# A change to a kernel

A Trainium2 kernel in Tile for eight cores. Each change is traced through the code before it is run; then its result is given, and at the end why.

## The reference

~~~python
import numpy as np
import jax
import jax.numpy as jnp
def _softmax(x, axis=-1):
    return jax.nn.softmax(x, axis=axis)
def _gelu(x):
    return jax.nn.gelu(x, approximate=True)
def _silu(x):
    return jax.nn.silu(x)
def _sigmoid(x):
    return jax.nn.sigmoid(x)
def _layernorm(x, axis=-1, eps=1e-05):
    m = jnp.mean(x, axis=axis, keepdims=True)
    v = jnp.var(x, axis=axis, keepdims=True)
    return (x - m) / jnp.sqrt(v + eps)
def _scatter_add(tgt, idx, src, axis=0):
    return tgt.at[idx].add(src)
def _segment_sum(src, seg, n):
    return jax.ops.segment_sum(src, seg, n)
kernel_name = 'mk_adaln_ffn_d1_seqx_r4_4272a4'
def setup_float32(seed: int=0):
    np.random.seed(seed)
    _w = jnp.asarray
    def _rec_inputs():
        import jax
        import jax.numpy as jnp
        _rk = jax.random.key(0)
        x = -0.000125 + 0.9999 * jax.random.normal(jax.random.fold_in(_rk, 1), (128, 64, 1024), jnp.float32)
        _lenS = 64 - jax.random.randint(jax.random.fold_in(_rk, 7), (128,), 0, max(1, 64 // 4) + 1, jnp.int32)
        _lenS2 = 64 - jax.random.randint(jax.random.fold_in(_rk, 8), (128,), 0, max(1, 64 // 4) + 1, jnp.int32)
        cond_128 = 0.0061147 + 1.02565 * jax.random.normal(jax.random.fold_in(_rk, 11), (128, 128), jnp.float32)
        return (x, cond_128)
    x, cond_128 = _rec_inputs()
    def _L0_cond_setup():
        import jax, jax.numpy as jnp
        import numpy as np
        K = 8
        T = 1.0
        D_EMBD = 128
        IN_C = 64
        OUT_C = 64
        BS = 32
        H = 1024
        HID = 128
        key = jax.random.key(0)
        ks = jax.random.split(key, 10)
        s = lambda fan_in: 1.0 / np.sqrt(fan_in)
        return {'x': jax.random.normal(ks[0], (BS, IN_C, H), dtype=jnp.float32), 'embedding': jax.random.normal(ks[1], (BS, D_EMBD), dtype=jnp.float32), 'W0': jax.random.normal(ks[2], (D_EMBD, HID), dtype=jnp.float32) * s(D_EMBD), 'b0': jnp.zeros((HID,), dtype=jnp.float32), 'W1': jax.random.normal(ks[3], (HID, HID), dtype=jnp.float32) * s(HID), 'b1': jnp.zeros((HID,), dtype=jnp.float32), 'W2': jax.random.normal(ks[4], (HID, K), dtype=jnp.float32) * s(HID), 'b2': jnp.zeros((K,), dtype=jnp.float32), 'weight': jax.random.normal(ks[5], (K, OUT_C, IN_C, 1), dtype=jnp.float32) * s(IN_C), 'bias_k': jax.random.normal(ks[6], (K, OUT_C), dtype=jnp.float32) * 0.1}
    _L0_cond_all = _L0_cond_setup()
    _L0_cond_in = {k: v for k, v in _L0_cond_all.items() if k in ('W0', 'b0', 'W1', 'b1', 'W2', 'b2', 'weight', 'bias_k')}
    del _L0_cond_all
    def _L0_ffn_setup():
        import jax, jax.numpy as jnp
        import numpy as np
        K_TOP = 8
        key = jax.random.key(0)
        k1, k2, k3 = jax.random.split(key, 3)
        B, S, H, E = (4, 1024, 1024, 64)
        hidden_states = jax.random.normal(k1, (B, S, H), dtype=jnp.float32)
        router_weight = jax.random.normal(k2, (E, H), dtype=jnp.float32)
        router_bias = jnp.zeros((E,), dtype=jnp.float32)
        expert_bias = jax.random.normal(k3, (E, H), dtype=jnp.float32) * 0.1
        return {'hidden_states': hidden_states, 'router_weight': router_weight, 'router_bias': router_bias, 'expert_bias': expert_bias}
    _L0_ffn_all = _L0_ffn_setup()
    _L0_ffn_in = {k: v for k, v in _L0_ffn_all.items() if k in ('router_weight', 'router_bias', 'expert_bias')}
    del _L0_ffn_all
    return {'x': x, 'cond_128': cond_128, 'L0_cond_W0': _L0_cond_in['W0'], 'L0_cond_b0': _L0_cond_in['b0'], 'L0_cond_W1': _L0_cond_in['W1'], 'L0_cond_b1': _L0_cond_in['b1'], 'L0_cond_W2': _L0_cond_in['W2'], 'L0_cond_b2': _L0_cond_in['b2'], 'L0_cond_weight': _L0_cond_in['weight'], 'L0_cond_bias_k': _L0_cond_in['bias_k'], 'L0_ffn_router_weight': _L0_ffn_in['router_weight'], 'L0_ffn_router_bias': _L0_ffn_in['router_bias'], 'L0_ffn_expert_bias': _L0_ffn_in['expert_bias']}
def reference_float32(x, cond_128, L0_cond_W0, L0_cond_b0, L0_cond_W1, L0_cond_b1, L0_cond_W2, L0_cond_b2, L0_cond_weight, L0_cond_bias_k, L0_ffn_router_weight, L0_ffn_router_bias, L0_ffn_expert_bias):
    import jax
    import jax.numpy as jnp
    def _L0_cond_ref(x, embedding, W0, b0, W1, b1, W2, b2, weight, bias_k):
        import jax, jax.numpy as jnp
        import numpy as np
        K = 8
        T = 1.0
        D_EMBD = 128
        IN_C = 64
        OUT_C = 64
        BS = 32
        H = 1024
        HID = 128
        h = jax.nn.gelu(embedding @ W0 + b0, approximate=False)
        h = jax.nn.gelu(h @ W1 + b1, approximate=False)
        att = jax.nn.softmax((h @ W2 + b2) / T, axis=-1)
        agg_w = jnp.einsum('bk,koi->boi', att, weight[..., 0])
        agg_b = att @ bias_k
        out = jnp.einsum('boi,bih->boh', agg_w, x) + agg_b[:, :, None]
        return out
    def _L0_ffn_ref(hidden_states, router_weight, router_bias, expert_bias):
        import jax, jax.numpy as jnp
        import numpy as np
        K_TOP = 8
        B, S, H = hidden_states.shape
        E = router_weight.shape[0]
        T = B * S
        flat = hidden_states.reshape(T, H)
        logits = jnp.einsum('th,eh->te', flat, router_weight) + router_bias
        scores = jax.nn.softmax(logits, axis=-1)
        topk_w, topk_idx = jax.lax.top_k(scores, K_TOP)
        w_sum = topk_w.sum(axis=-1, keepdims=True)
        w_dense = jnp.zeros((T, E), dtype=scores.dtype).at[jnp.arange(T)[:, None], topk_idx].add(topk_w)
        bias_mix = jnp.einsum('te,eh->th', w_dense, expert_bias)
        out = flat * w_sum + bias_mix
        return out.reshape(B, S, H)
    x = x + _L0_ffn_ref(_L0_cond_ref(x, cond_128, L0_cond_W0, L0_cond_b0, L0_cond_W1, L0_cond_b1, L0_cond_W2, L0_cond_b2, L0_cond_weight, L0_cond_bias_k), L0_ffn_router_weight, L0_ffn_router_bias, L0_ffn_expert_bias)
    return x
_drawn_inputs = setup_float32
def setup_float32(seed=0):
    import zlib
    import numpy as np
    out = dict(_drawn_inputs(seed))
    spreads = {'L0_cond_b0': (0.0, 0.524),
     'L0_cond_b1': (0.0, 0.291),
     'L0_cond_b2': (0.0, 0.278),
     'L0_ffn_router_bias': (0.0, 2.0)}
    factors = {}
    for name, (base, spread) in spreads.items():
        noise = np.random.default_rng([zlib.crc32(name.encode()), seed]).standard_normal(out[name].shape)
        drawn = base * np.exp(spread * noise) if base else spread * noise
        out[name] = jnp.asarray(drawn.astype(out[name].dtype))
    for name, factor in factors.items():
        out[name] = (out[name] * factor).astype(out[name].dtype)
    return out
def setup_inputs():
    return {k: jnp.asarray(v).astype(jnp.bfloat16) for k, v in setup_float32(0).items()}
def reference(**inputs):
    out = reference_float32(**{k: v.astype(jnp.float32) for k, v in inputs.items()})
    return jax.tree.map(lambda v: v.astype(jnp.bfloat16), out)
~~~

## The kernel

This version passes the check below.

~~~python
from concourse import bass, mybir
from concourse.libnrt import PhysicalAddress, get_dma_mask_from_physical, logical_to_physical_core_id
BF16 = mybir.dt.bfloat16
F32 = mybir.dt.float32
AF = mybir.ActivationFunctionType
OP = mybir.AluOpType
X = mybir.AxisListType.X
R = 8
T = 8
def input_shard_spec():
    ax = ("core_a", "core_b", "hbm")
    return {"x": (ax, None, None), "cond_128": (ax, None)}
def kernel(tc, ins, outs):
    nc = tc.nc
    PE, DVE, ACT, POOL, SP = nc.tensor, nc.vector, nc.scalar, nc.gpsimd, nc.sync
    out = outs[0]
    xr = ins["x"][:, :, :].rearrange("(t b) i h -> t (b i) h", b=2)
    outr = out[:, :, :].rearrange("(r t b) i h -> r t (b i) h", r=R, b=2)
    from contextlib import ExitStack
    with ExitStack() as es:
        cp = es.enter_context(tc.sbuf_pool(name="cp", bufs=1))
        wk = es.enter_context(tc.sbuf_pool(name="wk", bufs=2))
        ps_t = es.enter_context(tc.psum_pool(name="ps_t", bufs=2))
        ps_s = es.enter_context(tc.psum_pool(name="ps_s", bufs=4))
        ps_o = es.enter_context(tc.psum_pool(name="ps_o", bufs=2))
        recv = [[cp.tile([128, 1024], BF16, name=f"recv{t}_{r}") for r in range(1, R)] for t in range(T)]
        xt = [cp.tile([128, 1024], BF16, name=f"xt{t}") for t in range(T)]
        ot = [cp.tile([128, 1024], BF16, name=f"ot{t}") for t in range(T)]
        cond = cp.tile([16, 128], BF16, name="cond")
        W0 = cp.tile([128, 128], BF16, name="W0")
        W1 = cp.tile([128, 128], BF16, name="W1")
        W2 = cp.tile([128, 8], BF16, name="W2")
        b0 = cp.tile([1, 128], BF16, name="b0")
        b1 = cp.tile([1, 128], BF16, name="b1")
        b2 = cp.tile([1, 8], BF16, name="b2")
        WK = cp.tile([128, 4, 64], BF16, name="WK")
        bk = cp.tile([8, 64], BF16, name="bk")
        rb = cp.tile([1, 64], BF16, name="rb")
        Rn = cp.tile([64, 1024], BF16, name="Rn")
        EB = cp.tile([65, 1024], BF16, name="EB")
        ident = cp.tile([128, 128], BF16, name="ident")
        delta = cp.tile([128, 16], BF16, name="delta")
        onesm = cp.tile([128, 128], BF16, name="onesm")
        ATbd = cp.tile([128, T, 2, 16, 4], BF16, name="ATbd")
        row = lambda ap: ap.rearrange("(z p) -> z p", z=1)
        ET = mybir.EngineType
        def sm(shape, dt=F32):
            return ps_s.tile(shape, dt, name="sm", tag="sm")
        def wt(shape, name, dt=F32):
            return wk.tile(shape, dt, name=name, tag=name)
        def x_half(t, g):
            pT = ps_t.tile([128, 4, 128], BF16, name="pT", tag="pT")
            for c in range(4):
                PE.transpose(pT[:, c, :], xt[t][:, (4 * g + c) * 128:(4 * g + c + 1) * 128], ident[:])
            return pT
        def x_router(xT, lo, hi, pX):
            for c in range(lo, hi):
                PE.matmul(pX[:], xT[:, c, :], RT[:, c, :], start=(c == 0), stop=(c == 7))
        def mix(t):
            pO = [ps_o.tile([128, 512], F32, name="pO", tag="pO") for h in range(2)]
            for h in range(2):
                PE.matmul(pO[h][:], AT2(t), xt[t][:, 512 * h:512 * h + 512], start=True, stop=False)
            return pO
        def AT2(t):
            return ATbd[:, t].rearrange("p a o g -> p (a o g)")
        es.enter_context(tc.manual_schedule(engines={ET.PE, ET.DVE, ET.Activation, ET.SP, ET.Pool}))
        if True:
            POOL.dma_start(out=b0[:], in_=row(ins["L0_cond_b0"][:]))
            POOL.dma_start(out=b1[:], in_=row(ins["L0_cond_b1"][:]))
            DVE.memset(onesm[:], 1.0)
            DVE.memset(ident[:], 1.0)
            POOL.affine_select(ident[:], ident[:], [[-1, 128]], OP.is_equal, 0.0, base=0, channel_multiplier=1)
            POOL.dma_start(out=b2[:], in_=row(ins["L0_cond_b2"][:]))
            POOL.dma_start(out=bk[:], in_=ins["L0_cond_bias_k"][:, :])
            POOL.dma_start(out=rb[:], in_=row(ins["L0_ffn_router_bias"][:]))
            nc.scalar.preload_act_table(AF.Gelu)
            SP.dma_start(out=cond[:], in_=ins["cond_128"][:, :])
            SP.dma_start(out=W0[:], in_=ins["L0_cond_W0"][:, :])
            SP.dma_start(out=W1[:], in_=ins["L0_cond_W1"][:, :])
            SP.dma_start(out=W2[:], in_=ins["L0_cond_W2"][:, :])
            SP.dma_start(out=Rn[:], in_=ins["L0_ffn_router_weight"][:, :])
            for h in range(2):
                SP.dma_start(out=xt[0][:, 512 * h:512 * h + 512], in_=xr[0][:, 512 * h:512 * h + 512])
            SP.dma_start(
                out=WK[:], in_=ins["L0_cond_weight"][:, :, :, :].rearrange("k (o g) i z -> (k o) g (i z)", g=4))
            SP.dma_start(out=xt[1][:], in_=xr[1])
            SP.dma_start(out=EB[0:64, :], in_=ins["L0_ffn_expert_bias"][:, :])
            for t in range(2, T):
                SP.dma_start(out=xt[t][:], in_=xr[t])
            DVE.memset(ATbd[:], 0.0)
            DVE.memset(EB[64:65, :], 1.0)
            DVE.tensor_reduce(delta[:], ident[:].rearrange("p (k o) -> p o k", k=8), X, OP.max)
            spare = ps_o.tile([128, 512], F32, name="pO", tag="pO")
            def busy(n):
                for _ in range(n):
                    PE.matmul(spare[:, 0:128], onesm[:], onesm[:], start=True, stop=True)
            busy(16)
            pc = sm([128, 16], BF16)
            PE.transpose(pc[:], cond[:], ident[0:16, 0:16])
            condT = cp.tile([128, 16], BF16, name="condT")
            DVE.tensor_copy(condT[:], pc[:])
            busy(2)
            p1 = sm([128, 16])
            PE.matmul(p1[:], b0[:], onesm[0:1, 0:16], start=True, stop=False)
            PE.matmul(p1[:], W0[:], condT[:], start=False, stop=True)
            h1 = cp.tile([128, 16], BF16, name="h1")
            ACT.activation(h1[:], p1[:], AF.Gelu)
            p2 = sm([128, 16])
            busy(3)
            PE.matmul(p2[:], W1[:], h1[:], start=True, stop=False)
            PE.matmul(p2[:], b1[:], onesm[0:1, 0:16], start=False, stop=True)
            h2 = cp.tile([128, 16], BF16, name="h2")
            ACT.activation(h2[:], p2[:], AF.Gelu)
            nc.scalar.preload_act_table(AF.Exp)
            busy(3)
            p3 = sm([16, 8])
            PE.matmul(p3[:], h2[:], W2[:], start=True, stop=False)
            PE.matmul(p3[:], onesm[0:1, 0:16], b2[:], start=False, stop=True)
            am = cp.tile([16, 1], F32, name="am")
            DVE.tensor_reduce(am[:], p3[:], X, OP.max, negate=True)
            RT = cp.tile([128, 8, 64], BF16, name="RT")
            pR = sm([128, 8, 64], BF16)
            for c in range(8):
                PE.transpose(pR[:, c], Rn[:, c * 128:(c + 1) * 128], ident[0:64, 0:64])
            DVE.tensor_copy(RT[:], pR[:])
            ae = cp.tile([16, 8], F32, name="ae")
            asum = cp.tile([16, 1], F32, name="asum")
            ACT.activation(ae[:], p3[:], AF.Exp, bias=am[:, 0:1], accum_out=asum[:])
            xT = wt([128, 8, 128], "xT", BF16)
            pTa = x_half(0, 0)
            ACT.copy(xT[:, 0:4], pTa[:])
            pTb = x_half(0, 1)
            ar = cp.tile([16, 1], F32, name="ar")
            DVE.reciprocal(ar[:], asum[:])
            attr = cp.tile([16, 8, 16], BF16, name="attr")
            DVE.tensor_scalar(attr[:], ae[:].unsqueeze(2).to_broadcast([16, 8, 16]), ar[:, 0:1], None, OP.mult)
            DVE.tensor_copy(xT[:, 4:8], pTb[:])
            pS = sm([T, 64])
            def row_sums(lo, hi):
                for c in range(lo, hi):
                    PE.matmul(pS[:], onesm[:, 0:T], RT[:, c], start=(c == 0), stop=(c == 7))
            row_sums(0, 4)
            pB = sm([128, 16])
            PE.matmul(pB[:], attr[:].rearrange("p k o -> p (k o)"), ident[0:16, 0:16], start=True, stop=True)
            pK = sm([8, 16])
            PE.matmul(pK[:], attr[:, :, 0], ident[0:16, 0:16], start=True, stop=True)
            row_sums(4, 8)
            pX = sm([128, 64])
            x_router(xT, 0, 4, pX)
            rs8 = cp.tile([T, 64], BF16, name="rs8")
            attD = cp.tile([128, 2, T, 16], BF16, name="attD")
            def spread(lo, hi):
                DVE.tensor_tensor(
                    attD[:, :, lo:hi], delta[:].unsqueeze(1).unsqueeze(1).to_broadcast([128, 2, hi - lo, 16]),
                    pB[:].rearrange("p (t a) -> p a t", a=2)[:, :, lo:hi].unsqueeze(3).to_broadcast(
                        [128, 2, hi - lo, 16]), OP.mult)
            def experts(lo, hi):
                pA = [sm([128, 4, hi - lo, 16]) for a in range(2)]
                for a in range(2):
                    for g in range(4):
                        PE.matmul(
                            pA[a][64 * a:64 * a + 64, g], WK[:, g], attD[:, a, lo:hi], start=True, stop=True)
                return pA
            def experts_out(pA, lo, hi, ev):
                for a in range(2):
                    h = slice(64 * a, 64 * a + 64)
                    ev[a](ATbd[h, lo:hi, a], pA[a][h].rearrange("p g t o -> p t o g"))
            spread(0, 1)
            attK = cp.tile([8, 2, T], BF16, name="attK")
            ACT.copy(attK[:], pK[:].rearrange("p (t a) -> p a t", a=2))
            ACT.copy(rs8[:], pS[:])
            spread(1, T)
            pA = experts(0, 1)
            x_router(xT, 4, 8, pX)
            pG = ps_t.tile([T, 2, 64], F32, name="pT", tag="pT")
            for a in range(2):
                PE.matmul(pG[:, a], attK[:, a], bk[:], start=True, stop=True)
            experts_out(pA, 0, 1, (ACT.copy, DVE.tensor_copy))
            xR = wt([128, 64], "xR", BF16)
            DVE.tensor_copy(xR[:], pX[:])
            brow = cp.tile([T, 128], BF16, name="brow")
            ACT.copy(brow[:], pG[:].rearrange("p a o -> p (a o)"))
            pL = sm([128, 64])
            pL2 = sm([128, 64])
            for q in (pL, pL2):
                PE.matmul(q[:], onesm[0:1, :], rb[:], start=True, stop=False)
                PE.matmul(q[:], brow[0:1, :], rs8[0:1, :], start=False, stop=False)
            for q in (pL, pL2):
                PE.matmul(q[:], AT2(0), xR[:], start=False, stop=True)
            sel = cp.tile([T, T, 64], BF16, name="sel")
            POOL.tensor_tensor(
                sel[:], rs8[:].unsqueeze(1).to_broadcast([T, T, 64]),
                ident[0:T, 0:T].unsqueeze(2).to_broadcast([T, T, 64]), OP.mult)
            for t in range(T):
                nxt = t + 1 < T
                pO = mix(t)
                pW = sm([65, 128])
                PE.matmul(pW[64:65, :], ident[0:T, t:t + 1], brow[:], start=True, stop=True)
                if t == 0:
                    L, L2 = pL, pL2
                else:
                    L = L2 = wt([128, 64], "L")
                    DVE.tensor_copy(L[:], pL[:])
                nm = wt([128, 1], "nm")
                DVE.tensor_reduce(nm[:], L[:], X, OP.max, negate=True)
                m8 = wt([128, 8], "m8")
                DVE.max(m8[:], L[:])
                p = wt([128, 64], "p")
                s = wt([128, 1], "s")
                ACT.activation(p[:], L2[:], AF.Exp, bias=nm[:, 0:1], accum_out=s[:])
                p8 = wt([128, 8], "p8")
                s8 = wt([128, 1], "s8")
                ACT.activation(p8[:], m8[:], AF.Exp, bias=nm[:, 0:1], accum_out=s8[:])
                if nxt:
                    xT = wt([128, 8, 128], "xT", BF16)
                    pT = x_half(t + 1, 0)
                    ACT.copy(xT[:, 0:4], pT[:])
                lr = wt([128, 64], "lr")
                DVE.match_replace(lr[:], m8[:], L[:], -3.0e38)
                msk = wt([128, 64], "msk")
                DVE.tensor_tensor(msk[:], L[:], lr[:], OP.not_equal)
                r8 = wt([128, 1], "r8")
                DVE.reciprocal(r8[:], s8[:])
                wq = wt([128, 64], "wq", BF16)
                DVE.scalar_tensor_tensor(wq[:], p[:], r8[:, 0:1], msk[:], OP.mult, OP.mult)
                rs = wt([128, 1], "rs")
                DVE.reciprocal(rs[:], s[:])
                ws = wt([128, 1], "ws")
                DVE.tensor_tensor(ws[:], s8[:], rs[:], OP.mult)
                PE.matmul(pW[0:64, :], wq[:], ident[:], start=True, stop=True)
                wT = wt([65, 128], "wT", BF16)
                DVE.tensor_copy(wT[:], pW[:])
                for h in range(2):
                    sl = slice(512 * h, 512 * h + 512)
                    PE.matmul(pO[h][:], wT[:], EB[:, sl], start=False, stop=True)
                    if t == 0 and h == 1:
                        y = wt([128, 512], "y", BF16)
                        ACT.activation(y[:], pO[h][:], AF.Copy, scale=ws[:, 0:1])
                        DVE.tensor_tensor(ot[t][:, sl], y[:], xt[t][:, sl], OP.add)
                    else:
                        DVE.scalar_tensor_tensor(ot[t][:, sl], pO[h][:], ws[:, 0:1], xt[t][:, sl], OP.mult, OP.add)
                if nxt:
                    pT = x_half(t + 1, 1)
                    ACT.copy(xT[:, 4:8], pT[:])
                if t == 0:
                    pA = experts(1, T)
                    experts_out(pA, 1, T, (ACT.copy, DVE.tensor_copy))
                if nxt:
                    pX = sm([128, 64])
                    x_router(xT, 0, 8, pX)
                    xR = wt([128, 64], "xR", BF16)
                    ACT.copy(xR[:], pX[:])
                    pL = sm([128, 64])
                    PE.matmul(pL[:], onesm[0:1, :], rb[:], start=True, stop=False)
                    PE.matmul(pL[:], brow[:], sel[:, t + 1], start=False, stop=False)
                    PE.matmul(pL[:], AT2(t + 1), xR[:], start=False, stop=True)
        halves = [(0, 512), (512, 1024)]
        whole = [(0, 1024)]
        def cut(t, i):
            return halves if t == 0 and i < 2 else whole
        shared = {0: [[i] for i in range(7)], 1: [[0], [1], [2], [3, 4], [5, 6]], 2: [[0, 1], [2, 3], [4, 5, 6]],
                  3: [[0, 1, 2], [3, 4, 5, 6]], 4: [[0, 1, 2, 3], [4, 5, 6]]}
        sem_of, n_sems = {}, 0
        for t in range(T):
            for grp in shared.get(t, [list(range(7))]):
                for piece in range(len(cut(t, grp[0]))):
                    for i in grp:
                        sem_of[t, i, piece] = n_sems
                    n_sems += 1
        with tc.collective(
            replica_groups=[list(range(R))], shared_outs=[r[:] for rr in recv for r in rr], sems=n_sems,
        ) as cc:
            for arm in tc.SwitchCoreId([mybir.EngineType.Pool, mybir.EngineType.SP], n=256):
                lg = arm.logical
                rank = lg % R
                par = arm.node_id_4 & 1
                root = PhysicalAddress.from_phys(logical_to_physical_core_id(lg - rank, par, trn_type="TRN2"))
                def mask_of(r):
                    src = logical_to_physical_core_id(lg - rank + r, par, trn_type="TRN2")
                    return get_dma_mask_from_physical(src, root.phys)
                near = [r for r in range(1, R) if mask_of(r) == 0xFFFF]
                far = [r for r in range(1, R) if r not in near]
                order = near[:2] + far[:3] + near[2:] + far[3:]
                if rank == 0:
                    cc.wait_entry_barrier(synchronizes=[])
                    for t in range(T):
                        for lo, hi in halves if t == 0 else whole:
                            SP.dma_start(out=outr[0, t][:, lo:hi], in_=ot[t][:, lo:hi])
                        for grp in shared.get(t, [list(range(7))]):
                            for piece, (lo, hi) in enumerate(cut(t, grp[0])):
                                cc.wait_inc(
                                    cc.sems[sem_of[t, grp[0], piece]],
                                    sum(bin(mask_of(order[i])).count("1") for i in grp),
                                    acquire=[recv[t][order[i] - 1][:, lo:hi] for i in grp])
                                for i in grp:
                                    r = order[i]
                                    SP.dma_start(out=outr[r, t][:, lo:hi], in_=recv[t][r - 1][:, lo:hi])
                else:
                    i = order.index(rank)
                    for t in range(T):
                        for piece, (lo, hi) in enumerate(cut(t, i)):
                            cc.remote_dma(
                                recv[t][rank - 1][:, lo:hi], ot[t][:, lo:hi],
                                remote_sem=cc.sems[sem_of[t, i, piece]],
                                pid=root.pnc, routing_id=root.rid, dma_engine_mask=mask_of(rank),
                            )
~~~

## The check

Each version is built for the chip and then run in the instruction-level simulator with its race detector on. The run must end, and the outputs must be finite and agree with the reference within bounds. A version can fail by a data race, a semaphore race, a deadlock, NaN or inf, wrong values, a read of memory that it has not written, or a refusal by the build. The simulator fills memory that was never written with NaN and refuses most reads of bytes that still belong to an earlier tile. Tile gives a tile its slot at its first write; tiles of one tag take their slots in the order in which the code first writes them, while other ready work may be reordered; a deadlock over slots is found when the kernel is built.

## Change 1, to the kernel above

~~~diff
--- before.py
+++ after.py
@@ -34,7 +34,7 @@
         b1 = cp.tile([1, 128], BF16, name="b1")
         b2 = cp.tile([1, 8], BF16, name="b2")
         WK = cp.tile([128, 4, 64], BF16, name="WK")
-        bk = cp.tile([8, 64], BF16, name="bk")
+        bk = cp.tile([128, 64], BF16, name="bk")
         rb = cp.tile([1, 64], BF16, name="rb")
         Rn = cp.tile([64, 1024], BF16, name="Rn")
         EB = cp.tile([65, 1024], BF16, name="EB")
@@ -68,17 +68,20 @@
             POOL.dma_start(out=b0[:], in_=row(ins["L0_cond_b0"][:]))
             POOL.dma_start(out=b1[:], in_=row(ins["L0_cond_b1"][:]))
             DVE.memset(onesm[:], 1.0)
+            DVE.memset(bk[:], 0.0)
             DVE.memset(ident[:], 1.0)
             POOL.affine_select(ident[:], ident[:], [[-1, 128]], OP.is_equal, 0.0, base=0, channel_multiplier=1)
             POOL.dma_start(out=b2[:], in_=row(ins["L0_cond_b2"][:]))
-            POOL.dma_start(out=bk[:], in_=ins["L0_cond_bias_k"][:, :])
+            POOL.dma_start(
+                out=bk[:].rearrange("(k o) z -> k o z", k=8)[:, 0], in_=ins["L0_cond_bias_k"][:, :])
             POOL.dma_start(out=rb[:], in_=row(ins["L0_ffn_router_bias"][:]))
+            POOL.memset(EB[64:65, :], 1.0)
             nc.scalar.preload_act_table(AF.Gelu)
             SP.dma_start(out=cond[:], in_=ins["cond_128"][:, :])
             SP.dma_start(out=W0[:], in_=ins["L0_cond_W0"][:, :])
             SP.dma_start(out=W1[:], in_=ins["L0_cond_W1"][:, :])
+            SP.dma_start(out=Rn[:], in_=ins["L0_ffn_router_weight"][:, :])
             SP.dma_start(out=W2[:], in_=ins["L0_cond_W2"][:, :])
-            SP.dma_start(out=Rn[:], in_=ins["L0_ffn_router_weight"][:, :])
             for h in range(2):
                 SP.dma_start(out=xt[0][:, 512 * h:512 * h + 512], in_=xr[0][:, 512 * h:512 * h + 512])
             SP.dma_start(
@@ -88,7 +91,6 @@
             for t in range(2, T):
                 SP.dma_start(out=xt[t][:], in_=xr[t])
             DVE.memset(ATbd[:], 0.0)
-            DVE.memset(EB[64:65, :], 1.0)
             DVE.tensor_reduce(delta[:], ident[:].rearrange("p (k o) -> p o k", k=8), X, OP.max)
             spare = ps_o.tile([128, 512], F32, name="pO", tag="pO")
             def busy(n):
@@ -113,16 +115,16 @@
             ACT.activation(h2[:], p2[:], AF.Gelu)
             nc.scalar.preload_act_table(AF.Exp)
             busy(3)
-            p3 = sm([16, 8])
-            PE.matmul(p3[:], h2[:], W2[:], start=True, stop=False)
-            PE.matmul(p3[:], onesm[0:1, 0:16], b2[:], start=False, stop=True)
-            am = cp.tile([16, 1], F32, name="am")
-            DVE.tensor_reduce(am[:], p3[:], X, OP.max, negate=True)
             RT = cp.tile([128, 8, 64], BF16, name="RT")
             pR = sm([128, 8, 64], BF16)
             for c in range(8):
                 PE.transpose(pR[:, c], Rn[:, c * 128:(c + 1) * 128], ident[0:64, 0:64])
+            p3 = sm([16, 8])
+            PE.matmul(p3[:], h2[:], W2[:], start=True, stop=False)
+            PE.matmul(p3[:], onesm[0:1, 0:16], b2[:], start=False, stop=True)
             DVE.tensor_copy(RT[:], pR[:])
+            am = cp.tile([16, 1], F32, name="am")
+            DVE.tensor_reduce(am[:], p3[:], X, OP.max, negate=True)
             ae = cp.tile([16, 8], F32, name="ae")
             asum = cp.tile([16, 1], F32, name="asum")
             ACT.activation(ae[:], p3[:], AF.Exp, bias=am[:, 0:1], accum_out=asum[:])
@@ -139,15 +141,13 @@
             def row_sums(lo, hi):
                 for c in range(lo, hi):
                     PE.matmul(pS[:], onesm[:, 0:T], RT[:, c], start=(c == 0), stop=(c == 7))
-            row_sums(0, 4)
+            row_sums(0, 8)
             pB = sm([128, 16])
             PE.matmul(pB[:], attr[:].rearrange("p k o -> p (k o)"), ident[0:16, 0:16], start=True, stop=True)
-            pK = sm([8, 16])
-            PE.matmul(pK[:], attr[:, :, 0], ident[0:16, 0:16], start=True, stop=True)
-            row_sums(4, 8)
+            rs8 = cp.tile([T, 64], BF16, name="rs8")
+            ACT.copy(rs8[:], pS[:])
             pX = sm([128, 64])
             x_router(xT, 0, 4, pX)
-            rs8 = cp.tile([T, 64], BF16, name="rs8")
             attD = cp.tile([128, 2, T, 16], BF16, name="attD")
             def spread(lo, hi):
                 DVE.tensor_tensor(
@@ -166,24 +166,24 @@
                     h = slice(64 * a, 64 * a + 64)
                     ev[a](ATbd[h, lo:hi, a], pA[a][h].rearrange("p g t o -> p t o g"))
             spread(0, 1)
-            attK = cp.tile([8, 2, T], BF16, name="attK")
-            ACT.copy(attK[:], pK[:].rearrange("p (t a) -> p a t", a=2))
-            ACT.copy(rs8[:], pS[:])
+            attK = cp.tile([128, 2, T], BF16, name="attK")
+            ACT.copy(attK[:], pB[:].rearrange("p (t a) -> p a t", a=2))
             spread(1, T)
             pA = experts(0, 1)
-            x_router(xT, 4, 8, pX)
             pG = ps_t.tile([T, 2, 64], F32, name="pT", tag="pT")
             for a in range(2):
                 PE.matmul(pG[:, a], attK[:, a], bk[:], start=True, stop=True)
+            x_router(xT, 4, 8, pX)
+            pL = sm([128, 64])
+            pL2 = sm([128, 64])
+            for q in (pL, pL2):
+                PE.matmul(q[:], onesm[0:1, :], rb[:], start=True, stop=False)
             experts_out(pA, 0, 1, (ACT.copy, DVE.tensor_copy))
             xR = wt([128, 64], "xR", BF16)
             DVE.tensor_copy(xR[:], pX[:])
             brow = cp.tile([T, 128], BF16, name="brow")
             ACT.copy(brow[:], pG[:].rearrange("p a o -> p (a o)"))
-            pL = sm([128, 64])
-            pL2 = sm([128, 64])
             for q in (pL, pL2):
-                PE.matmul(q[:], onesm[0:1, :], rb[:], start=True, stop=False)
                 PE.matmul(q[:], brow[0:1, :], rs8[0:1, :], start=False, stop=False)
             for q in (pL, pL2):
                 PE.matmul(q[:], AT2(0), xR[:], start=False, stop=True)
@@ -213,8 +213,9 @@
                 ACT.activation(p8[:], m8[:], AF.Exp, bias=nm[:, 0:1], accum_out=s8[:])
                 if nxt:
                     xT = wt([128, 8, 128], "xT", BF16)
-                    pT = x_half(t + 1, 0)
-                    ACT.copy(xT[:, 0:4], pT[:])
+                    for g in range(2):
+                        pT = x_half(t + 1, g)
+                        ACT.copy(xT[:, 4 * g:4 * g + 4], pT[:])
                 lr = wt([128, 64], "lr")
                 DVE.match_replace(lr[:], m8[:], L[:], -3.0e38)
                 msk = wt([128, 64], "msk")
@@ -239,9 +240,6 @@
                         DVE.tensor_tensor(ot[t][:, sl], y[:], xt[t][:, sl], OP.add)
                     else:
                         DVE.scalar_tensor_tensor(ot[t][:, sl], pO[h][:], ws[:, 0:1], xt[t][:, sl], OP.mult, OP.add)
-                if nxt:
-                    pT = x_half(t + 1, 1)
-                    ACT.copy(xT[:, 4:8], pT[:])
                 if t == 0:
                     pA = experts(1, T)
                     experts_out(pA, 1, T, (ACT.copy, DVE.tensor_copy))
~~~

### Trace

1. The hunks, in order.
- `bk` grows from [8, 64] to [128, 64].
- `DVE.memset(bk[:], 0.0)` is added, and the bias DMA now writes every sixteenth row of `bk`. The ones row `EB[64:65, :]` moves from DVE to POOL.
- The `Rn` load moves ahead of `W2` on SP.
- `pR` is now written before `p3` (tag sm); the copy to `RT` comes before `am` on DVE.
- `row_sums(0, 8)` runs at once, `pK` is gone, and the `rs8` copy comes earlier on ACT.
- `attK` becomes [128, 2, 8] and reads `pB`. The second `x_router` part moves behind `pG`. The `rb` matmuls of `pL` and `pL2` move ahead of `experts_out`.
- In the loop, both halves of the next transpose (tag pT) are issued together.

2. Is the new bias product the same sum? `attr[:]` is flattened to 128 columns as p = 16k + o, so `pB[p, b]` = att[b, k] for every o. `attK[:, a, t]` is column 2t + a of `pB`. `bk` holds bias_k[k] at row 16k and zero elsewhere. With a = 1, t = 3 the sum over 128 rows has eight nonzero terms, att[7, k]·bias_k[k], for rows 0, 16, ..., 112. That is the old product of `pK` and the eight-row `bk`. Rounding is unchanged: `attr` is bf16, the identity matmul reproduces it, and the copy to bf16 loses nothing.

3. Is the destination of the bias DMA legal? `rearrange("(k o) z -> k o z", k=8)[:, 0]` leaves [8, 64], with step 16 rows in dim 0 and step 1 in the row. The Trainium skill's DMA rules warn against later dims that step whole partitions, since the partition comes from dim 0. Here index 0 removes the `o` dim, so only dim 0 steps partitions. The rule that dim 0 steps exactly one row is stated for compute engines, and this is a DMA. Source and destination are both [8, 64] bf16, so there is no cast.

4. Are rows between the DMA rows written, and before the DMA? `DVE.memset(bk[:], 0.0)` covers all 128 rows. It precedes the DMA in the code and overlaps its bytes in the same tile, so Tile orders the two. `pG`'s matmuls read `bk` after both. No row is unwritten, and bytes per partition stay 128.

5. `POOL.memset(EB[64:65, :], 1.0)` writes SBUF at partition 64; POOL may write SBUF. The SP load fills rows 0 to 63, disjoint from it. Both are complete before the first `PE.matmul(pO[h][:], wT[:], EB[:, sl], ...)` through tile dependencies. The `Rn` and `W2` exchange alters only issue order; each reader still depends on its own tile.

6. Sm slots, four banks, in first-write order: pc 1, p1 2, p2 3, pR 4, p3 5, pS 6, pB 7, pX 8, pA[0] 9, pA[1] 10, pL 11, pL2 12, pW 13.
- p3 needs pc freed by the `condT` copy. pS needs p1 freed by the first Gelu. pB needs p2 freed by the second Gelu.
- pX needs pR freed by `DVE.tensor_copy(RT[:], pR[:])`, which depends only on the transposes.
- pA[0] needs p3 freed by `am` and `ae`. pA[1] needs pS freed by the `rs8` copy, which is now ahead of `attK` on ACT.

7. The tight place is pL. When its `rb` matmul is reached, pB, pX, pA[0] and pA[1] hold all four slots. pB is freed by `spread(0, 1)`, `attK` and `spread(1, T)`, none of which needs a later PE instruction. pL2 then needs one of pX, pA[0] or pA[1], and their readers (`experts_out`, the `xR` copy) stand later in the code than pL2's first write. Does that close a cycle? On PE, the experts, the `pG` matmuls and `x_router(xT, 4, 8, pX)` all stand ahead of the `rb` matmuls.
- ACT goes on with `rs8`, `attK`, then the copy of pA[0].
- DVE goes on with both spreads, the copy of pA[1], then `xR`.
- None of these reads pL or pL2. PE waits, another engine frees a slot, and PE continues. There is no cycle.

8. PE order before that point: `pG` needs `attK` (ACT, from pB) and a ps_t slot, freed by the copies of `pTa` or `pTb`. The copy of `pTb` sits on DVE behind `attr`, which depends on `ae`, `asum` and earlier PE work. `x_router(xT, 4, 8, pX)` needs that same copy. Every wait points backwards.

9. pB now has readers on two engines: DVE in `spread`, ACT in `attK`. The Trainium skill's PSUM page says that two engines on one bank and quadrant collide even when both only read. Is anything holding them apart? Tile serialises any pair of two engines on the same bank within a tensor. The three reads of the single tile pB are therefore chained: spread, attK, spread. That chain has no PE instruction in it, so it adds no deadlock.

10. Accumulation groups. pX is opened by `x_router(xT, 0, 4, pX)` and continued after the expert and `pG` matmuls. Those write pA and pG, which are other tiles in other banks, so their start flags leave pX's bits alone. pL and pL2 open with `rb`, then add `brow` by `rs8`, then `AT2(0)` by `xR`. Each has its own bank, and each has one start and one stop. pS gets c = 0 to 7 in one run.

11. Loop, tag pT, two slots.
- t = 0: the earlier tiles are pTa, pTb, pG; the new pair needs pTb freed (done by DVE) and pG freed by the `brow` copy, which precedes both Exp activations on ACT.
- t = 3: the pair for t = 4 takes the slots of the pair for t = 3, copied to `xT` in trip 2.
- t = 7: `nxt` is false, so no pair is made.
- PE now meets the second half before `wq`'s matmul. The ACT copies behind it wait on the two Exps, which need `nm` and `m8` from DVE and nothing from `wq`. `xT` is filled for g = 0 and 1, all eight chunks, before `x_router(xT, 0, 8, pX)`.

12. Sm slots at t = 0 in the loop: pL and pL2 are live and two slots come free for pW and the next tile. `experts(1, T)` then needs pL2 (read by the Exp) or pL (read through `msk`), both of which were issued before the `wT` copy. pX and pL of the next trip follow once pW and pA are copied out. Nothing circular appears. The spare pO bank has only PE writes and is released before mix's second half.

13. The collective part and its semaphore counts are untouched; `ot` has the same writers.

14. Weighing: no fault was found. The riskiest new accesses are pL2's early first write with all slots held, closed by `x_router(xT, 4, 8, pX)` and `experts(0, 1)` standing ahead of it on PE, and the strided `bk` destination, closed by its dim 0 carrying the only partition step. The remaining doubt is how the builder treats that strided view. The forecast is that the version passes.

Verdict before the run: it passes the check (chance of passing: 87 in 100).

### Result

The version passed the check.

## Why change 1 passed

A near version gave wrong values:

~~~text
AssertionError: relative error 4.328956e-02 > 2e-2
assert 0.043289561632496885 < 0.02
~~~

From that version to this one:

~~~diff
--- before.py
+++ after.py
@@ -69,4 +69,5 @@
             POOL.dma_start(out=b1[:], in_=row(ins["L0_cond_b1"][:]))
             DVE.memset(onesm[:], 1.0)
+            DVE.memset(bk[:], 0.0)
             DVE.memset(ident[:], 1.0)
             POOL.affine_select(ident[:], ident[:], [[-1, 128]], OP.is_equal, 0.0, base=0, channel_multiplier=1)
@@ -75,4 +76,5 @@
                 out=bk[:].rearrange("(k o) z -> k o z", k=8)[:, 0], in_=ins["L0_cond_bias_k"][:, :])
             POOL.dma_start(out=rb[:], in_=row(ins["L0_ffn_router_bias"][:]))
+            POOL.memset(EB[64:65, :], 1.0)
             nc.scalar.preload_act_table(AF.Gelu)
             SP.dma_start(out=cond[:], in_=ins["cond_128"][:, :])
@@ -89,7 +91,5 @@
             for t in range(2, T):
                 SP.dma_start(out=xt[t][:], in_=xr[t])
-            DVE.memset(bk[:], 0.0)
             DVE.memset(ATbd[:], 0.0)
-            DVE.memset(EB[64:65, :], 1.0)
             DVE.tensor_reduce(delta[:], ident[:].rearrange("p (k o) -> p o k", k=8), X, OP.max)
             spare = ps_o.tile([128, 512], F32, name="pO", tag="pO")
~~~

The place most easily broken is `bk`. Its DMA, through `bk[:].rearrange("(k o) z -> k o z", k=8)[:, 0]`, fills only rows 0, 16, ..., 112 of 128, while `pG` sums all 128. The other rows must be zero and the eight must survive. `DVE.memset(bk[:], 0.0)` stands ahead of the DMA, so the overlapping writes leave the zeros first and the biases last. The rule comes from Tile's description and the code: it tracks write-after-write in code order, and so keeps the order written, right or wrong.

In the near version that memset stands after the DMA, behind the `xt` loads. Tile then orders it after the DMA and erases all eight bias rows: no race, no unwritten byte. `pG` and `brow` become zero. `agg_b` then drops from the logits, through `brow` by `rs8` and `sel`, and from the output, through `pW` and `wT`. The values stay finite, which fits the message's relative error of 4.328956e-02 against 2e-2; the message names no buffer. Moving the ones row of `EB` to POOL changes no value, since the SP load covers only rows 0 to 63. The near version's fault would harm a chip too (not run).

The trace in hindsight. Step 4 decided it: "It precedes the DMA in the code and overlaps its bytes", so the memset cannot erase the biases. Step 14 ranked the risk elsewhere, on the early write of `pL2` and the strided view, and did not list that order.

Step 12 is false in a detail: "pX and pL of the next trip follow once pW and pA are copied out". At t = 0, `pW` and `pA[0]` take the two free slots and `pA[1]` one of those of `pL` and `pL2`; `pX` takes the other, so only the next `pL` needs `pW` or `pA` copied out. No deadlock follows.

The pass settles the builder's acceptance of the strided destination, the doubt that step 14 left, and the slot order of steps 6 to 8.

To carry over. When a tile is zeroed whole and then partly filled by a DMA, check that the memset stands before the DMA in code order: Tile keeps the written order of overlapping writes, so a memset placed later silently erases the data.
